# A change to a kernel

A Trainium2 kernel in Tile for eight cores. Each change is traced through the code before it is run; then its result is given, and at the end why.

## The inputs

From the reference program:

~~~python
kernel_name = 'mk_cond_resid_d4_seqx_r2_b9a6c9'
~~~

The reference program's inputs, by name, type and shape, before any split over the cores:

~~~text
x: bfloat16 [128, 128, 2048]
cond_128: bfloat16 [128, 128]
fside_S_0: bfloat16 [128]
L0_cond_weight: bfloat16 [128, 32, 9]
L0_cond_c_weight: bfloat16 [128, 128]
L1_cond_W0: bfloat16 [128, 128]
L1_cond_b0: bfloat16 [128]
L1_cond_W1: bfloat16 [128, 128]
L1_cond_b1: bfloat16 [128]
L1_cond_W2: bfloat16 [128, 8]
L1_cond_b2: bfloat16 [8]
L1_cond_weight: bfloat16 [8, 128, 128, 1]
L1_cond_bias_k: bfloat16 [8, 128]
L2_cond_W0: bfloat16 [128, 128]
L2_cond_b0: bfloat16 [128]
L2_cond_W1: bfloat16 [128, 128]
L2_cond_b1: bfloat16 [128]
L2_cond_W2: bfloat16 [128, 8]
L2_cond_b2: bfloat16 [8]
L2_cond_weight: bfloat16 [8, 128, 128, 1]
L2_cond_bias_k: bfloat16 [8, 128]
L3_cond_weight: bfloat16 [128, 32, 9]
L3_cond_c_weight: bfloat16 [128, 128]
~~~

## The kernel

This version passes the check below.

~~~python
from contextlib import ExitStack
from concourse import bass, mybir
from concourse.libnrt import ArmIdentity, get_dma_mask_from_physical
from concourse.masks import make_identity
NB = 18
NSLOT = 4
NRING = 9
NARMS = 128
L = 2048
H = L // 4
BF = mybir.dt.bfloat16
F32 = mybir.dt.float32
ACTF = mybir.ActivationFunctionType
ALU = mybir.AluOpType
AX = mybir.AxisListType
ET = mybir.EngineType
def input_shard_spec():
    return {}
def _routes():
    arms = [ArmIdentity(k, n=NARMS) for k in range(NARMS)]
    return {a.logical: a for a in arms}
def kernel(tc, ins, outs):
    nc = tc.nc
    out = outs[0]
    x = ins["x"]
    with ExitStack() as es:
        pool = es.enter_context(tc.tile_pool(name="keep", bufs=1))
        pbig = es.enter_context(tc.tile_pool(name="pbig", bufs=6, space=bass.MemoryType.PSUM))
        psml = es.enter_context(tc.tile_pool(name="psml", bufs=2, space=bass.MemoryType.PSUM))
        def ps_small(shape, dt, name):
            return psml.tile(shape, dt, name=name, tag="psml")
        def pbig_tile(name, shape=(128, H), dt=F32):
            return pbig.tile(list(shape), dt, name=name, tag="pbig")
        def sb(name, shape, dt=BF, tag=None):
            return pool.tile(shape, dt, name=name, tag=tag or name)
        def pair(name, shape, dt=BF):
            return [sb(f"{name}{i}", shape, dt) for i in range(2)]
        rbuf = sb("rbuf", [128, NSLOT, 7, L])
        o_ring = [sb(f"o{i}", [128, L]) for i in range(NRING)]
        xn = pair("xn", [128, L])
        X_t = pair("X", [128, 4, 514])
        P_t = pair("P", [128, 4, 514])
        y_t = pair("y", [128, 4, H])
        acc_t = pair("acc", [128, 128], F32)
        m0_t = pair("m0", [128, 129])
        m1_t = pair("m1", [128, 128])
        MT_t = pair("MT", [128, 128])
        bm_t = pair("bm", [128, 4], F32)
        ident = sb("ident", [128, 129])
        cond = sb("cond", [128, 128])
        W0 = pair("W0", [128, 128])
        W1 = pair("W1", [128, 128])
        W2 = sb("W2", [128, 2, 8])
        brow = sb("brow", [1, 5, 128])
        b2row = sb("b2row", [1, 2, 8])
        bk = sb("bk", [8, 2, 128])
        wn = pair("wn", [128, 32, 9])
        wp = pair("wp", [128, 16, 32])
        cw = pair("cw", [128, 128])
        wk = pair("wk", [128, 8, 128])
        w2T = sb("w2T", [128, 8, 128])
        Wt = pair("Wt", [128, 12, 128])
        onesb = sb("onesb", [1, 128])
        warm = sb("warm", [1, 8], F32)
        S = sb("S", [128, 4, 32])
        G = sb("G", [128, 4], F32)
        condT = sb("condT", [128, NB])
        bias = sb("bias", [128, 2, NB], F32)
        ex = sb("ex", [128, 2, NB, 8], F32)
        att = sb("att", [128, 2, NB, 8], F32)
        rs = sb("rs", [128, 2, NB], F32)
        bkT = sb("bkT", [128, 2, 8], F32)
        bv = sb("bv", [128, 2, NB], F32)
        b1v = sb("b1v", [128, NB])
        b2rep = sb("b2rep", [128, 4, NB], F32)
        dg = o_ring[NRING - 1][:].rearrange("p (i k c) -> p i k c", i=2, k=8)
        zeros = o_ring[0]
        ident_sq = ident[:, 0:128]
        def load_x(r, p):
            b = p * 2 + r if r < 2 else p * 16 + (r - 2)
            nc.sync.dma_start(out=xn[r % 2][:], in_=x[bass.ds(b, 1), :, :].rearrange("o c l -> (o c) l"))
        def load_wk(i):
            nc.sync.dma_start(
                out=wk[i][:],
                in_=ins[f"L{i + 1}_cond_weight"][:, :, :, :].rearrange("k o i u -> o k (i u)"),
            )
        phys = _routes()
        es.enter_context(tc.manual_schedule())
        nc.vector.memset(zeros[:, 0:128], 0.0)
        nc.scalar.dma_start(out=cond[:], in_=ins["cond_128"][:, :])
        nc.sync.dma_start(out=wn[0][:], in_=ins["L0_cond_weight"][:, :, :])
        pid_sp = nc.sync.partition_id()
        for i in (0, 1):
            nc.scalar.dma_start(out=W0[i][:], in_=ins[f"L{i + 1}_cond_W0"][:, :])
        for i in (0, 1):
            nc.scalar.dma_start(out=W1[i][:], in_=ins[f"L{i + 1}_cond_W1"][:, :])
        load_x(0, pid_sp)
        nc.sync.dma_start(out=cw[0][:], in_=ins["L0_cond_c_weight"][:, :])
        load_wk(0)
        load_wk(1)
        for i in (0, 1):
            nc.gpsimd.dma_start(out=brow[:, i, :], in_=ins[f"L{i + 1}_cond_b0"][:].unsqueeze(0))
        nc.gpsimd.memset(ident[:, 128:129], 0.0)
        make_identity(nc, ident_sq)
        for i in (0, 1):
            nc.gpsimd.dma_start(out=brow[:, 2 + i, :], in_=ins[f"L{i + 1}_cond_b1"][:].unsqueeze(0))
        for i in (0, 1):
            nc.gpsimd.dma_start(out=W2[:, i, :], in_=ins[f"L{i + 1}_cond_W2"][:, :])
        for i in (0, 1):
            nc.gpsimd.dma_start(out=b2row[:, i, :], in_=ins[f"L{i + 1}_cond_b2"][:].unsqueeze(0))
        nc.gpsimd.dma_start(out=brow[:, 4, :], in_=ins["fside_S_0"][:].unsqueeze(0))
        for i in (0, 1):
            nc.gpsimd.dma_start(out=bk[:, i, :], in_=ins[f"L{i + 1}_cond_bias_k"][:, :])
        nc.vector.memset(onesb[:], 1.0)
        for P in X_t + P_t:
            nc.vector.memset(P[:, :, 0:1], 0.0)
            nc.vector.memset(P[:, :, 513:514], 0.0)
        for w in wp:
            nc.vector.memset(w[:, 0:3, :], 0.0)
            nc.vector.memset(w[:, 12:16, :], 0.0)
        nc.vector.memset(G[:], 0.0)
        for g in range(4):
            nc.vector.memset(G[32 * g : 32 * g + 32, g : g + 1], 1.0)
        nc.scalar.activation(warm[:], onesb[:, 0:8], ACTF.Gelu)
        pid = nc.partition_id()
        load_x(1, pid_sp)
        nc.sync.dma_start(out=wn[1][:], in_=ins["L3_cond_weight"][:, :, :])
        nc.sync.dma_start(out=cw[1][:], in_=ins["L3_cond_c_weight"][:, :])
        def warm_pe(n):
            pz = ps_small([128, 128], F32, "pz")
            for _ in range(n):
                nc.tensor.matmul(pz[:], lhsT=zeros[:, 0:128], rhs=zeros[:, 0:128], start=True, stop=True)
        def evac(eng, o, i, b=None):
            if eng == "A":
                if b is None:
                    nc.scalar.copy(o, i)
                else:
                    nc.scalar.activation(o, i, ACTF.Identity, bias=b)
            elif b is None:
                nc.vector.tensor_copy(o, i)
            else:
                nc.vector.tensor_scalar(o, i, b, None, op0=ALU.add)
        def wp_fill(i, eng):
            eng.tensor_copy(wp[i][:, 3:12, :], wn[i][:].rearrange("p c t -> p t c"))
            eng.tensor_tensor(wp[i][:, 7, :], wp[i][:, 7, :], S[:, 0, :], op=ALU.add)
        def conv_weights(i, engs):
            for a in range(0, 12, 4):
                pw = pbig_tile("pw", (128, 4, 128), BF)
                for b in range(4):
                    nc.tensor.transpose(
                        pw[:, b, :],
                        wp[i][:, a + b : a + b + 4, :].rearrange("p t c -> p (t c)"),
                        ident_sq,
                    )
                evac(engs[a // 4], Wt[i][:, a : a + 4, :], pw[:])
        def conv_bias(i):
            pc = ps_small([128, 128], BF, "pc")
            nc.tensor.transpose(pc[:], cw[i][:], ident_sq)
            cwT = sb(f"cwT{i}", [128, 128])
            nc.vector.tensor_copy(cwT[:], pc[:])
            pb = ps_small([128, NB], F32, "pb")
            nc.tensor.matmul(pb[:], lhsT=cwT[:], rhs=condT[:], start=True, stop=False)
            nc.tensor.matmul(pb[:], lhsT=brow[:, 4, :], rhs=onesb[:, 0:NB], start=False, stop=True)
            nc.vector.tensor_copy(bias[:, i, :], pb[:])
        def mlp(W, rhs, rows, h):
            ph = ps_small([128, 2, NB], F32, "ph")
            for i in (0, 1):
                nc.tensor.matmul(ph[:, i, :], lhsT=W[i][:], rhs=rhs(i), start=True, stop=False)
                nc.tensor.matmul(
                    ph[:, i, :], lhsT=brow[:, rows + i, :], rhs=onesb[:, 0:NB], start=False, stop=True
                )
            nc.scalar.activation(h[:], ph[:], ACTF.Gelu)
        def logits(r0, n):
            lg = ps_small([128, 2, n, 8], F32, "lg")
            direct = n <= 2
            for i in (0, 1):
                for r in range(n):
                    if direct:
                        nc.tensor.matmul(
                            lg[:, i, r, :], lhsT=onesb[:], rhs=b2row[:, i, :], start=True, stop=False
                        )
                    nc.tensor.matmul(
                        lg[:, i, r, :],
                        lhsT=h2[:, i, r0 + r : r0 + r + 1].broadcast_to([128, 128]),
                        rhs=W2[:, i, :],
                        start=not direct,
                        stop=True,
                    )
            return lg
        def softmax(lg, r0, n):
            mx = sb(f"mx{r0}", [128, 2, n], F32)
            d = sb(f"d{r0}", [128, 2, n, 8], F32)
            e = ex[:, :, r0 : r0 + n, :]
            src = lg
            if n > 2:
                pb2 = ps_small([128, 2, 8], F32, "pb2")
                nc.tensor.matmul(pb2[:], lhsT=onesb[:], rhs=b2row[:], start=True, stop=True)
                b2all = sb("b2all", [128, 2, 8], F32)
                nc.vector.tensor_copy(b2all[:], pb2[:])
                nc.vector.tensor_tensor(
                    d[:], lg[:], b2all[:].unsqueeze(2).broadcast_to([128, 2, n, 8]), op=ALU.add
                )
                src = d
            nc.vector.tensor_reduce(mx[:], src[:], axis=AX.X, op=ALU.max)
            nc.vector.tensor_tensor(
                d[:], src[:], mx[:].unsqueeze(3).broadcast_to([128, 2, n, 8]), op=ALU.subtract
            )
            nc.scalar.activation(e, d[:], ACTF.Exp)
        def normalise(r0, n):
            rr = slice(r0, r0 + n)
            mx = sb(f"sm{r0}", [128, 2, n], F32)
            nc.vector.tensor_reduce(mx[:], ex[:, :, rr, :], axis=AX.X, op=ALU.add)
            nc.vector.reciprocal(rs[:, :, rr], mx[:])
        def attention(r0, n):
            rr = slice(r0, r0 + n)
            nc.vector.tensor_tensor(
                att[:, :, rr, :],
                ex[:, :, rr, :],
                rs[:, :, rr].unsqueeze(3).broadcast_to([128, 2, n, 8]),
                op=ALU.mult,
            )
        def mix_bias(r0, n):
            rr = slice(r0, r0 + n)
            pr = sb(f"pr{r0}", [128, 2, n, 8], F32, tag=f"d{r0}")
            nc.vector.tensor_tensor(
                pr[:], att[:, :, rr, :], bkT[:].unsqueeze(2).broadcast_to([128, 2, n, 8]), op=ALU.mult
            )
            nc.vector.tensor_reduce(bv[:, :, rr], pr[:], axis=AX.X, op=ALU.add)
            nc.vector.tensor_copy(b1v[:, rr], bv[:, 0, rr])
            gb = sb(f"gb{r0}", [128, 4, n])
            nc.vector.tensor_tensor(
                gb[:],
                G[:].unsqueeze(2).broadcast_to([128, 4, n]),
                bv[:, 1, rr].unsqueeze(1).broadcast_to([128, 4, n]),
                op=ALU.mult,
            )
            p4 = ps_small([128, 4, n], F32, "p4")
            nc.tensor.matmul(p4[:], lhsT=S[:].rearrange("p a b -> p (a b)"), rhs=gb[:], start=True, stop=True)
            nc.vector.tensor_copy(b2rep[:, :, rr], p4[:])
        def mats_mm(r):
            m0, m1, MT, bm = m0_t[r % 2], m1_t[r % 2], MT_t[r % 2], bm_t[r % 2]
            pm = ps_small([128, 132], F32, "pm")
            nc.tensor.matmul(pm[:, 0:128], lhsT=m0[:, 0:128], rhs=m1[:], start=True, stop=True)
            for g in range(4):
                for j in range(4):
                    nc.tensor.matmul(
                        pm[32 * j : 32 * j + 32, 128 + g : 129 + g],
                        lhsT=m1[:, 32 * g : 32 * g + 32],
                        rhs=b1v[:, r : r + 1],
                        start=True,
                        stop=True,
                    )
            nc.scalar.copy(MT[:], pm[:, 0:128])
            nc.vector.tensor_tensor(bm[:], pm[:, 128:132], b2rep[:, :, r], op=ALU.add)
        def stt_ops(r):
            ops = []
            for k in range(8):
                for i, w in ((0, wk[0]), (1, w2T)):
                    m = (m0_t, m1_t)[i][r % 2][:, 0:128]
                    acc = acc_t[i]
                    def op(i=i, k=k, w=w, m=m, acc=acc):
                        nc.vector.scalar_tensor_tensor(
                            m if k == 7 else acc[:],
                            w[:, k, :],
                            att[:, i, r, k : k + 1],
                            ident_sq if k == 0 else acc[:],
                            op0=ALU.mult,
                            op1=ALU.add,
                        )
                    ops.append(op)
            return ops
        queue = []
        def pop(n):
            for _ in range(min(n, len(queue))):
                queue.pop(0)()
        def poly_g(r, g, eng):
            ps = pbig_tile("psx")
            xv = xn[r % 2][:].rearrange("p (m j) -> p j m", j=4)
            for j in range(4):
                nc.tensor.matmul(
                    ps[32 * j : 32 * j + 32, :],
                    lhsT=ident[:, 32 * g : 32 * g + 32],
                    rhs=xv[:, j, :],
                    start=True,
                    stop=True,
                )
            evac(eng, X_t[r % 2][:, g, 1:513], ps[:])
        def conv_jp(i, r, jp, eng):
            src = (X_t, P_t)[i][r % 2]
            if i == 0:
                dst = y_t[r % 2][:, jp, :]
            else:
                dst = o_ring[r % NRING][:].rearrange("p (m j) -> p m j", j=4)[:, :, jp]
            ps = pbig_tile("psc")
            for s in range(3):
                for g in range(4):
                    nc.tensor.matmul(
                        ps[32 * g : 32 * g + 32, :],
                        lhsT=Wt[i][:, 4 * s - jp + 3, 32 * g : 32 * g + 32],
                        rhs=src[:, g, s : s + H],
                        start=s == 0,
                        stop=s == 2,
                    )
            evac(eng, dst, ps[:], bias[:, i, r : r + 1])
        def mix_g(r, g, eng):
            y, MT, bm = y_t[r % 2], MT_t[r % 2], bm_t[r % 2]
            ps = pbig_tile("psm")
            for j in range(4):
                nc.tensor.matmul(
                    ps[32 * j : 32 * j + 32, :],
                    lhsT=MT[:, 32 * g : 32 * g + 32],
                    rhs=y[:, j, :],
                    start=True,
                    stop=True,
                )
            evac(eng, P_t[r % 2][:, g, 1:513], ps[:], bm[:, g : g + 1])
        def body(r, hi, after_mix=None):
            for g in range(4):
                mix_g(r, g, "ADAA"[g])
                if g == 1:
                    pop(4)
            if after_mix:
                after_mix()
            if r + 1 < hi:
                for jp in range(4):
                    conv_jp(0, r + 1, jp, "ADAA"[jp])
                    if jp == 1:
                        pop(4)
            if r + 2 < hi:
                for g in range(4):
                    poly_g(r + 2, g, "ADAA"[g])
                    if g == 1:
                        pop(4)
                if r + 4 < hi:
                    load_x(r + 4, pid)
            for jp in range(4):
                conv_jp(1, r, jp, "ADAA"[jp])
                if jp == 1:
                    pop(16)
                    if r + 1 < hi:
                        mats_mm(r + 1)
            if r + 2 < hi:
                queue.extend(stt_ops(r + 2))
        warm_pe(14)
        pt = ps_small([128, 128], BF, "pt")
        nc.tensor.transpose(pt[:], cond[:], ident_sq)
        nc.vector.tensor_copy(condT[:, 0:2], pt[:, bass.ds(pid * 2, 2)])
        nc.vector.tensor_copy(condT[:, 2:NB], pt[:, bass.ds(pid * 16, 16)])
        for g in range(4):
            q = slice(32 * g, 32 * g + 32)
            nc.vector.tensor_copy(S[q, :, :], ident[q, q].unsqueeze(1).broadcast_to([32, 4, 32]))
        wp_fill(0, nc.vector)
        warm_pe(8)
        conv_weights(0, "ADA")
        h1 = sb("h1", [128, 2, NB])
        h2 = sb("h2", [128, 2, NB])
        warm_pe(4)
        mlp(W0, lambda i: condT[:], 0, h1)
        poly_g(0, 0, "A")
        poly_g(0, 1, "D")
        mlp(W1, lambda i: h1[:, i, :], 2, h2)
        nc.scalar.activation(warm[:], onesb[:, 0:8], ACTF.Exp)
        poly_g(0, 2, "D")
        poly_g(0, 3, "A")
        lg = logits(0, 2)
        softmax(lg, 0, 2)
        conv_bias(0)
        for k in range(8):
            nc.vector.tensor_scalar(dg[:, 0, k, :], ident_sq, ex[:, 0, 0, k : k + 1], None, op0=ALU.mult)
        for k in range(8):
            nc.gpsimd.tensor_scalar(dg[:, 1, k, :], ident_sq, ex[:, 1, 0, k : k + 1], None, op0=ALU.mult)
        wp_fill(1, nc.gpsimd)
        conv_jp(0, 0, 0, "A")
        conv_jp(0, 0, 1, "A")
        conv_jp(0, 0, 2, "A")
        normalise(0, 2)
        pa = ps_small([128, 256], F32, "pa")
        for k in range(8):
            nc.tensor.matmul(pa[:, 0:128], lhsT=dg[:, 0, k, :], rhs=wk[0][:, k, :], start=k == 0, stop=k == 7)
        conv_jp(0, 0, 3, "D")
        for k in range(8):
            nc.tensor.matmul(pa[:, 128:256], lhsT=wk[1][:, k, :], rhs=dg[:, 1, k, :], start=k == 0, stop=k == 7)
        for i, m in ((0, m0_t[0]), (1, m1_t[0])):
            nc.vector.scalar_tensor_tensor(
                m[:, 0:128],
                pa[:, 128 * i : 128 * i + 128],
                rs[:, i, 0:1],
                ident_sq,
                op0=ALU.mult,
                op1=ALU.add,
            )
        pk = ps_small([128, 2, 8], BF, "pk")
        for i in (0, 1):
            nc.tensor.transpose(pk[:, i, :], bk[:, i, :], ident[0:8, 0:8])
        nc.vector.tensor_copy(bkT[:], pk[:])
        attention(0, 2)
        mix_bias(0, 2)
        mats_mm(0)
        conv_weights(1, "DAD")
        conv_bias(1)
        for a in (0, 4):
            pw = pbig_tile("pw2", (128, 4, 128), BF)
            for b in range(4):
                nc.tensor.transpose(pw[:, b, :], wk[1][:, a + b, :], ident_sq)
            evac("AD"[a // 4], w2T[:, a : a + 4, :], pw[:])
        for g in range(4):
            poly_g(1, g, "ADAD"[g])
        queue.extend(stt_ops(1))
        def rest():
            lg = logits(2, NB - 2)
            softmax(lg, 2, NB - 2)
            normalise(2, NB - 2)
            attention(2, NB - 2)
            mix_bias(2, NB - 2)
        with tc.collective(replica_groups=[list(range(8))], shared_outs=[rbuf[:]], sems=2 * NSLOT + 1) as cc:
            recv, credit, done = cc.sems[:NSLOT], cc.sems[NSLOT : 2 * NSLOT], cc.sems[2 * NSLOT]
            def exchange(lo, hi):
                for arm in tc.SwitchCoreId(engines=[ET.Pool, ET.SP], n=NARMS):
                    rank = arm.logical % 8
                    base = arm.logical - rank
                    root = phys[base]
                    if rank != 0:
                        mask = get_dma_mask_from_physical(int(arm), int(root))
                        for r in range(lo, hi):
                            s = r % NSLOT
                            if r >= NSLOT:
                                cc.wait_inc(credit[s], 1, block_collective=True)
                            cc.remote_dma(
                                rbuf[:, s, rank - 1, :],
                                o_ring[r % NRING][:],
                                remote_sem=recv[s],
                                pid=root.pa.pnc,
                                routing_id=root.pa.rid,
                                dma_engine_mask=mask,
                            )
                        continue
                    peers = [phys[base + p] for p in range(1, 8)]
                    tot = sum(bin(get_dma_mask_from_physical(int(q), int(arm))).count("1") for q in peers)
                    if lo == 0:
                        for r in range(2):
                            nc.sync.dma_start(out=out[r, :, :], in_=o_ring[r][:])
                    sent = 0
                    for r in range(lo, hi):
                        s = r % NSLOT
                        cc.wait_inc(recv[s], tot, acquire=[rbuf[:, s, :, :]])
                        for p in range(1, 8):
                            b = 2 * p + r if r < 2 else 16 * p + r - 2
                            nc.sync.dma_start(out=out[b, :, :], in_=rbuf[:, s, p - 1, :])
                        if r + NSLOT < NB:
                            for p, q in enumerate(peers):
                                m = get_dma_mask_from_physical(int(arm), int(q))
                                cc.remote_sem_update(
                                    credit[s],
                                    pid=q.pa.pnc,
                                    routing_id=q.pa.rid,
                                    dma_engine_mask=m & -m,
                                    release=[rbuf[:, s, p, :]],
                                    local_sem=done,
                                )
                                sent += 1
                    if sent:
                        cc.wait_inc(done, sent, block_collective=True)
            cut = NRING
            with tc.If(pid > 0) as cmp:
                state = list(queue)
                load_x(2, pid)
                load_x(3, pid)
                for r in range(cut):
                    body(r, NB, rest if r == 0 else None)
                saved = list(queue)
            with cmp.Else():
                queue[:] = state
                for r in range(2):
                    body(r, 2)
            queue[:] = saved
            exchange(0, cut)
            with tc.If(pid > 0):
                for r in range(cut, NB):
                    body(r, NB)
            exchange(cut, NB)
~~~

## The check

Each version is built for the chip and then run in the instruction-level simulator with its race detector on. The run must end, and the outputs must be finite and agree with the reference within bounds. A version can fail by a data race, a semaphore race, a deadlock, NaN or inf, wrong values, a read of memory that it has not written, or a refusal by the build. The simulator fills memory that was never written with NaN and refuses most reads of bytes that still belong to an earlier tile. Tile gives a tile its slot at its first write; tiles of one tag take their slots in the order in which the code first writes them, while other ready work may be reordered; a deadlock over slots is found when the kernel is built.

## Change 1, to the kernel above

~~~diff
--- before.py
+++ after.py
@@ -172,7 +172,7 @@
             nc.scalar.activation(h[:], ph[:], ACTF.Gelu)
         def logits(r0, n):
             lg = ps_small([128, 2, n, 8], F32, "lg")
-            direct = n <= 2
+            direct = n == 1
             for i in (0, 1):
                 for r in range(n):
                     if direct:
@@ -187,25 +187,27 @@
                         stop=True,
                     )
             return lg
-        def softmax(lg, r0, n):
+        def shifted_logits(src, r0, n, b2=None):
             mx = sb(f"mx{r0}", [128, 2, n], F32)
             d = sb(f"d{r0}", [128, 2, n, 8], F32)
-            e = ex[:, :, r0 : r0 + n, :]
-            src = lg
-            if n > 2:
-                pb2 = ps_small([128, 2, 8], F32, "pb2")
-                nc.tensor.matmul(pb2[:], lhsT=onesb[:], rhs=b2row[:], start=True, stop=True)
-                b2all = sb("b2all", [128, 2, 8], F32)
-                nc.vector.tensor_copy(b2all[:], pb2[:])
+            if b2 is not None:
                 nc.vector.tensor_tensor(
-                    d[:], lg[:], b2all[:].unsqueeze(2).broadcast_to([128, 2, n, 8]), op=ALU.add
+                    d[:], src[:], b2[:].unsqueeze(2).broadcast_to([128, 2, n, 8]), op=ALU.add
                 )
                 src = d
             nc.vector.tensor_reduce(mx[:], src[:], axis=AX.X, op=ALU.max)
             nc.vector.tensor_tensor(
                 d[:], src[:], mx[:].unsqueeze(3).broadcast_to([128, 2, n, 8]), op=ALU.subtract
             )
-            nc.scalar.activation(e, d[:], ACTF.Exp)
+            return d
+        def exp_by_tanh(d, r0, n):
+            t = sb(f"t{r0}", [128, 2, n, 8], F32)
+            nc.scalar.activation(t[:], d[:], ACTF.Tanh, scale=0.5)
+            nc.vector.tensor_scalar(d[:], t[:], -1.0, 1.0, op0=ALU.mult, op1=ALU.add)
+            nc.vector.reciprocal(d[:], d[:])
+            nc.vector.scalar_tensor_tensor(
+                ex[:, :, r0 : r0 + n, :], t[:], 1.0, d[:], op0=ALU.add, op1=ALU.mult
+            )
         def normalise(r0, n):
             rr = slice(r0, r0 + n)
             mx = sb(f"sm{r0}", [128, 2, n], F32)
@@ -285,48 +287,46 @@
                     stop=True,
                 )
             evac(eng, X_t[r % 2][:, g, 1:513], ps[:])
-        def conv_jp(i, r, jp, eng):
+        def conv_jp(i, r, jp, eng, lo=0, hi=H):
             src = (X_t, P_t)[i][r % 2]
             if i == 0:
-                dst = y_t[r % 2][:, jp, :]
+                dst = y_t[r % 2][:, jp, lo:hi]
             else:
-                dst = o_ring[r % NRING][:].rearrange("p (m j) -> p m j", j=4)[:, :, jp]
+                dst = o_ring[r % NRING][:].rearrange("p (m j) -> p m j", j=4)[:, lo:hi, jp]
             ps = pbig_tile("psc")
             for s in range(3):
                 for g in range(4):
                     nc.tensor.matmul(
-                        ps[32 * g : 32 * g + 32, :],
+                        ps[32 * g : 32 * g + 32, 0 : hi - lo],
                         lhsT=Wt[i][:, 4 * s - jp + 3, 32 * g : 32 * g + 32],
-                        rhs=src[:, g, s : s + H],
+                        rhs=src[:, g, s + lo : s + hi],
                         start=s == 0,
                         stop=s == 2,
                     )
-            evac(eng, dst, ps[:], bias[:, i, r : r + 1])
-        def mix_g(r, g, eng):
+            evac(eng, dst, ps[:, 0 : hi - lo], bias[:, i, r : r + 1])
+        def mix_g(r, g, eng, lo=0, hi=H):
             y, MT, bm = y_t[r % 2], MT_t[r % 2], bm_t[r % 2]
             ps = pbig_tile("psm")
             for j in range(4):
                 nc.tensor.matmul(
-                    ps[32 * j : 32 * j + 32, :],
+                    ps[32 * j : 32 * j + 32, 0 : hi - lo],
                     lhsT=MT[:, 32 * g : 32 * g + 32],
-                    rhs=y[:, j, :],
+                    rhs=y[:, j, lo:hi],
                     start=True,
                     stop=True,
                 )
-            evac(eng, P_t[r % 2][:, g, 1:513], ps[:], bm[:, g : g + 1])
-        def body(r, hi, after_mix=None):
+            evac(eng, P_t[r % 2][:, g, 1 + lo : 1 + hi], ps[:, 0 : hi - lo], bm[:, g : g + 1])
+        def body(r, hi, poly_ahead=True, bias_late=False):
             for g in range(4):
                 mix_g(r, g, "ADAA"[g])
                 if g == 1:
                     pop(4)
-            if after_mix:
-                after_mix()
             if r + 1 < hi:
                 for jp in range(4):
                     conv_jp(0, r + 1, jp, "ADAA"[jp])
                     if jp == 1:
                         pop(4)
-            if r + 2 < hi:
+            if r + 2 < hi and poly_ahead:
                 for g in range(4):
                     poly_g(r + 2, g, "ADAA"[g])
                     if g == 1:
@@ -337,47 +337,54 @@
                 conv_jp(1, r, jp, "ADAA"[jp])
                 if jp == 1:
                     pop(16)
+                    if bias_late:
+                        mix_bias(2, NB - 2)
                     if r + 1 < hi:
                         mats_mm(r + 1)
             if r + 2 < hi:
                 queue.extend(stt_ops(r + 2))
-        warm_pe(14)
+        warm_pe(10)
+        for g in range(4):
+            q = slice(32 * g, 32 * g + 32)
+            nc.vector.tensor_copy(S[q, :, :], ident[q, q].unsqueeze(1).broadcast_to([32, 4, 32]))
         pt = ps_small([128, 128], BF, "pt")
         nc.tensor.transpose(pt[:], cond[:], ident_sq)
         nc.vector.tensor_copy(condT[:, 0:2], pt[:, bass.ds(pid * 2, 2)])
         nc.vector.tensor_copy(condT[:, 2:NB], pt[:, bass.ds(pid * 16, 16)])
-        for g in range(4):
-            q = slice(32 * g, 32 * g + 32)
-            nc.vector.tensor_copy(S[q, :, :], ident[q, q].unsqueeze(1).broadcast_to([32, 4, 32]))
         wp_fill(0, nc.vector)
-        warm_pe(8)
+        warm_pe(10)
         conv_weights(0, "ADA")
         h1 = sb("h1", [128, 2, NB])
         h2 = sb("h2", [128, 2, NB])
-        warm_pe(4)
         mlp(W0, lambda i: condT[:], 0, h1)
         poly_g(0, 0, "A")
+        conv_bias(0)
         poly_g(0, 1, "D")
         mlp(W1, lambda i: h1[:, i, :], 2, h2)
-        nc.scalar.activation(warm[:], onesb[:, 0:8], ACTF.Exp)
-        poly_g(0, 2, "D")
+        poly_g(0, 2, "A")
+        lg = logits(0, 1)
+        d0 = shifted_logits(lg, 0, 1)
+        exp_by_tanh(d0, 0, 1)
         poly_g(0, 3, "A")
-        lg = logits(0, 2)
-        softmax(lg, 0, 2)
-        conv_bias(0)
-        for k in range(8):
-            nc.vector.tensor_scalar(dg[:, 0, k, :], ident_sq, ex[:, 0, 0, k : k + 1], None, op0=ALU.mult)
-        for k in range(8):
-            nc.gpsimd.tensor_scalar(dg[:, 1, k, :], ident_sq, ex[:, 1, 0, k : k + 1], None, op0=ALU.mult)
         wp_fill(1, nc.gpsimd)
+        halves = [(i, k) for i in (0, 1) for k in range(8)]
+        for i, k in halves[:10]:
+            nc.vector.tensor_scalar(dg[:, i, k, :], ident_sq, ex[:, i, 0, k : k + 1], None, op0=ALU.mult)
+        for i, k in halves[10:]:
+            nc.scalar.activation(dg[:, i, k, :], ident_sq, ACTF.Copy, scale=ex[:, i, 0, k : k + 1])
         conv_jp(0, 0, 0, "A")
+        normalise(0, 1)
+        attention(0, 1)
+        pk = ps_small([128, 2, 8], BF, "pk")
+        for i in (0, 1):
+            nc.tensor.transpose(pk[:, i, :], bk[:, i, :], ident[0:8, 0:8])
+        nc.vector.tensor_copy(bkT[:], pk[:])
         conv_jp(0, 0, 1, "A")
-        conv_jp(0, 0, 2, "A")
-        normalise(0, 2)
+        conv_jp(0, 0, 2, "D")
         pa = ps_small([128, 256], F32, "pa")
         for k in range(8):
             nc.tensor.matmul(pa[:, 0:128], lhsT=dg[:, 0, k, :], rhs=wk[0][:, k, :], start=k == 0, stop=k == 7)
-        conv_jp(0, 0, 3, "D")
+        conv_jp(0, 0, 3, "A")
         for k in range(8):
             nc.tensor.matmul(pa[:, 128:256], lhsT=wk[1][:, k, :], rhs=dg[:, 1, k, :], start=k == 0, stop=k == 7)
         for i, m in ((0, m0_t[0]), (1, m1_t[0])):
@@ -389,29 +396,46 @@
                 op0=ALU.mult,
                 op1=ALU.add,
             )
-        pk = ps_small([128, 2, 8], BF, "pk")
-        for i in (0, 1):
-            nc.tensor.transpose(pk[:, i, :], bk[:, i, :], ident[0:8, 0:8])
-        nc.vector.tensor_copy(bkT[:], pk[:])
-        attention(0, 2)
-        mix_bias(0, 2)
+        conv_weights(1, "AAA")
+        mix_bias(0, 1)
         mats_mm(0)
-        conv_weights(1, "DAD")
+        lg = logits(1, 1)
+        d1 = shifted_logits(lg, 1, 1)
+        for g in range(4):
+            mix_g(0, g, "ADAD"[g])
         conv_bias(1)
+        exp_by_tanh(d1, 1, 1)
+        normalise(1, 1)
+        attention(1, 1)
         for a in (0, 4):
             pw = pbig_tile("pw2", (128, 4, 128), BF)
             for b in range(4):
                 nc.tensor.transpose(pw[:, b, :], wk[1][:, a + b, :], ident_sq)
             evac("AD"[a // 4], w2T[:, a : a + 4, :], pw[:])
+        queue.extend(stt_ops(1))
+        for jp in range(4):
+            conv_jp(1, 0, jp, "ADAD"[jp])
         for g in range(4):
-            poly_g(1, g, "ADAD"[g])
-        queue.extend(stt_ops(1))
-        def rest():
-            lg = logits(2, NB - 2)
-            softmax(lg, 2, NB - 2)
-            normalise(2, NB - 2)
-            attention(2, NB - 2)
-            mix_bias(2, NB - 2)
+            poly_g(1, g, "AADA"[g])
+        pop(8)
+        for jp in range(4):
+            conv_jp(0, 1, jp, "AAAD"[jp])
+        lg = logits(2, NB - 2)
+        pb2 = ps_small([128, 2, 8], F32, "pb2")
+        nc.tensor.matmul(pb2[:], lhsT=onesb[:], rhs=b2row[:], start=True, stop=True)
+        pop(8)
+        mix_bias(1, 1)
+        mats_mm(1)
+        b2all = sb("b2all", [128, 2, 8], F32)
+        nc.vector.tensor_copy(b2all[:], pb2[:])
+        load_x(2, pid)
+        for g in range(4):
+            poly_g(2, g, "AADA"[g])
+        d2 = shifted_logits(lg, 2, NB - 2, b2all)
+        nc.scalar.activation(ex[:, :, 2:NB, :], d2[:], ACTF.Exp)
+        normalise(2, NB - 2)
+        attention(2, NB - 2)
+        queue.extend(stt_ops(2))
         with tc.collective(replica_groups=[list(range(8))], shared_outs=[rbuf[:]], sems=2 * NSLOT + 1) as cc:
             recv, credit, done = cc.sems[:NSLOT], cc.sems[NSLOT : 2 * NSLOT], cc.sems[2 * NSLOT]
             def exchange(lo, hi):
@@ -461,18 +485,14 @@
                     if sent:
                         cc.wait_inc(done, sent, block_collective=True)
             cut = NRING
-            with tc.If(pid > 0) as cmp:
-                state = list(queue)
-                load_x(2, pid)
+            body(1, NB, poly_ahead=False, bias_late=True)
+            with tc.If(pid > 0):
                 load_x(3, pid)
-                for r in range(cut):
-                    body(r, NB, rest if r == 0 else None)
-                saved = list(queue)
-            with cmp.Else():
-                queue[:] = state
-                for r in range(2):
-                    body(r, 2)
-            queue[:] = saved
+                load_x(4, pid)
+                for g in range(4):
+                    poly_g(3, g, "ADAD"[g])
+                for r in range(2, cut):
+                    body(r, NB)
             exchange(0, cut)
             with tc.If(pid > 0):
                 for r in range(cut, NB):
~~~

### Trace

1. The diff, in order.
- `logits`: `direct = n == 1`.
- `softmax` is split into `shifted_logits` (tags `mx{r0}`, `d{r0}`) and `exp_by_tanh` (new tag `t{r0}`, writes `ex`). The `pb2`/`b2all` code moves out.
- `conv_jp`, `mix_g`: optional column range `lo:hi`, defaults 0 and 512.
- `body`: `after_mix` goes, `poly_ahead` gates the poly block, `bias_late` adds `mix_bias(2, 16)`.
- Prologue: `S` built earlier, `conv_bias(0)` earlier, `dg` filled by Vector (10) and Scalar (6), `pk` before `pa`, samples 0 and 1 done as n=1, all of sample 0 computed outside the `If`, `load_x(2)` and `poly_g(2)` outside too.
- Collective: `body(1, ...)` for every core; under `pid > 0`, `load_x(3)`, `load_x(4)`, `poly_g(3)`, bodies 2 to 8.

2. `logits(0, 1)`: is the bank's accumulation state sound? For i=0, `start=True` on the b2row product, then the W2 product with `start=not direct` = False and `stop=True`. Then i=1 starts on other columns. By the Trainium skill's PSUM page a start clears bits of the bank, not data; group 0 is already complete, so its sums stay. n=16 starts every product and adds `b2all` later. Sound.

3. Is `exp_by_tanh` the exponential? t = tanh(d/2), then d becomes 1 - t, then 1/(1-t), and `(t + 1.0) * d` gives (1+t)/(1-t) = e^d. Since d is at most 0, t lies in [-1, 0] and 1 - t in [1, 2], so no division by zero. `normalise` sums at least one entry equal to 1. Values hold.

4. `d` and `pr` share tag `d{r0}` with one slot. For r0=0 the last access of `d0` is in `exp_by_tanh`, before `mix_bias(0, 1)`. For r0=1 likewise. For r0=2 the Exp reads `d2` before `body(1)` runs `mix_bias(2, 16)`. No overlap.

5. `conv_jp` and `mix_g` with the defaults: `s + lo : s + hi` is s:s+512, `1 + lo : 1 + hi` is 1:513, the PSUM slice is 512 fp32, one bank. No call passes another range. Unchanged in effect.

6. Moved reads in the prologue. `S` is written from `ident` before `wp_fill(0)` reads `S[:, 0, :]`. `conv_bias(0)` follows both `condT` copies. All 16 `dg` blocks are written: halves 0 to 9 by Vector, 10 to 15 by Scalar with an fp32 [128,1] scale, which ScalarE takes as a pointer operand. `pk` is copied to `bkT` before `pa` and before `mix_bias(0, 1)`. `conv_weights(1)` follows `wp_fill(1)`, and `conv_bias(1)` precedes `conv_jp(1, 0, ...)`. `w2T` is filled before `stt_ops(1)` run. Each has its writer.

7. psml has two slots. Up to `lg = logits(1, 1)` each tile has had its last access before a third is needed. Then `lg = logits(2, 16)` takes one, `pb2` the other, and `mix_bias(1, 1)` writes `p4`, a third, before the code reaches `tensor_copy(b2all[:], pb2[:])`. Does `p4` wait for ever? The copy depends only on `pb2`'s matmul and the free `b2all`. If ready work may be reordered, as the check states, the copy goes ahead of the `b2rep` copy, `pb2` is freed, `p4` takes that bank, and `pm` follows after `p4`. Were Vector held strictly to the written order, `b2rep`'s copy would wait on `p4`, which waits on a copy behind it: a cycle. What `tc.manual_schedule()` enforces is not in the printed lines. This stays a risk rather than a proof.

8. The queue. `stt_ops(1)` has 16 operations; `pop(8)` twice empties it before `mats_mm(1)`. `stt_ops(2)` adds 16; `body(1)` pops 4, then 4, then up to 16, which takes the last 8 before `mats_mm(2)`. `mix_bias(2, 16)` precedes `mats_mm(2)`, so `b1v[:, 2]` and `b2rep[:, :, 2]` exist. Then `stt_ops(3)` is queued for `body(2)`. Counts agree.

9. Loads of x. `xn` has two buffers, r % 2. Unchanged inside `body`, at deeper indentation than the gate, stand `if r + 4 < hi:` and `load_x(r + 4, pid)`. Does gating the block drop a load? In the old code body 0 loads 4, body 1 loads 5, body 2 loads 6. In the new code samples 0 and 1 are loaded in the prologue, 2 before `poly_g(2)`, 3 and 4 under the `If`. `body(1, NB, poly_ahead=False, ...)` skips the whole block, and with it `load_x(5)`. `body(2)` runs `poly_g(4)` and then `load_x(6)`. `body(3)` runs `poly_g(5)` from `xn[1]`, and then `load_x(7)`.

10. What does `xn[1]` hold at `poly_g(5)`? Its last write is `load_x(3)`. No other line loads sample 5. So `X_t[1]` for r=5 is made from x of sample 3, while bias, mix matrices and output row belong to sample 5. The bytes were written, so there is neither NaN nor a stale-tile refusal, and Tile orders the accesses. Row 16p + 3 is wrong for all seven ranks p = 1 to 7. Sample 6 reads `xn[0]` after `load_x(6)` and sample 7 after `load_x(7)`, so the others recover.

11. Other ends. Rank 0 now also runs `load_x(2, pid)` with b = 0, in range; its outputs are rows 0 and 1 only. `dg` in `o_ring[8]` is read long before r=8. `exchange` keeps its waits and counts.

12. Weighing: the skipped load of sample 5 is certain on any schedule that runs. The slot cycle of step 7 would come first, at the build, but only if Vector may not take the ready copy. The forecast is finite but wrong values in seven output rows, with a slot deadlock as the alternative.

Verdict before the run: it gives wrong values (chance of passing: 3 in 100).

### Result

The version was refused by the build.

~~~text
ValueError: Not enough space for pool "keep" with 208.03125 kb per partition, max_allocated=0 in MemoryType.SB. There was 207.8740234375 kb per partition left
Pool allocated at kernel.py:35
~~~

## Trying a fix

The build finds pool "keep" needing 208.03125 kb, 213024 bytes per partition, with 207.8740234375 kb, 212863 bytes, left: 161 too many. With tiles rounded up to 32 bytes, splitting samples 0 and 1 adds 32 bytes each for mx, sm and gb, and `t = sb(f"t{r0}", ...)` adds two slots of 64: 224 over the kernel's 212800, while the two small d slots cost what the old one did. A repair must free at least 161 bytes. These short scratch tiles have successive, disjoint uses, so one tag per kind suffices and saves 64 bytes four times. Steps 9 and 10 found the missing `load_x(5, pid)`, which must follow `poly_g(3)`. Step 7's possible slot cycle closes once `b2all` is copied before `p4` needs a bank.

~~~diff
--- before.py
+++ after.py
@@ -189,5 +189,5 @@
             return lg
         def shifted_logits(src, r0, n, b2=None):
-            mx = sb(f"mx{r0}", [128, 2, n], F32)
+            mx = sb(f"mx{r0}", [128, 2, n], F32, tag="mx")
             d = sb(f"d{r0}", [128, 2, n, 8], F32)
             if b2 is not None:
@@ -202,5 +202,5 @@
             return d
         def exp_by_tanh(d, r0, n):
-            t = sb(f"t{r0}", [128, 2, n, 8], F32)
+            t = sb(f"t{r0}", [128, 2, n, 8], F32, tag="t")
             nc.scalar.activation(t[:], d[:], ACTF.Tanh, scale=0.5)
             nc.vector.tensor_scalar(d[:], t[:], -1.0, 1.0, op0=ALU.mult, op1=ALU.add)
@@ -211,5 +211,5 @@
         def normalise(r0, n):
             rr = slice(r0, r0 + n)
-            mx = sb(f"sm{r0}", [128, 2, n], F32)
+            mx = sb(f"sm{r0}", [128, 2, n], F32, tag="sm")
             nc.vector.tensor_reduce(mx[:], ex[:, :, rr, :], axis=AX.X, op=ALU.add)
             nc.vector.reciprocal(rs[:, :, rr], mx[:])
@@ -230,5 +230,5 @@
             nc.vector.tensor_reduce(bv[:, :, rr], pr[:], axis=AX.X, op=ALU.add)
             nc.vector.tensor_copy(b1v[:, rr], bv[:, 0, rr])
-            gb = sb(f"gb{r0}", [128, 4, n])
+            gb = sb(f"gb{r0}", [128, 4, n], tag="gb")
             nc.vector.tensor_tensor(
                 gb[:],
@@ -424,9 +424,9 @@
         pb2 = ps_small([128, 2, 8], F32, "pb2")
         nc.tensor.matmul(pb2[:], lhsT=onesb[:], rhs=b2row[:], start=True, stop=True)
+        b2all = sb("b2all", [128, 2, 8], F32)
+        nc.vector.tensor_copy(b2all[:], pb2[:])
         pop(8)
         mix_bias(1, 1)
         mats_mm(1)
-        b2all = sb("b2all", [128, 2, 8], F32)
-        nc.vector.tensor_copy(b2all[:], pb2[:])
         load_x(2, pid)
         for g in range(4):
@@ -492,4 +492,5 @@
                 for g in range(4):
                     poly_g(3, g, "ADAD"[g])
+                load_x(5, pid)
                 for r in range(2, cut):
                     body(r, NB)
~~~

The four shared tags bring the total to 212768 bytes, 95 under the limit. Each tile's last read precedes the next first write of its tag, all outside the If, so no slot wait closes a cycle. `p4` can take `pb2`'s bank in written order too. Sample 5 enters `xn[1]` after `poly_g(3)` and before `poly_g(5)`. Risk remains in the Copy activations with a pointer scale and in anything the space refusal hid. Chance of passing: 85 in 100.

The patched version passed the check.

The pass confirms that the pool now fits and that the tags reuse their slots soundly. It does not prove the moved `b2all` copy or `load_x(5, pid)` separately, since no run tested either alone; the patched version was not run on a chip. The patch cures the fault for the check and gives up only free overlap between successive scratch tiles. `cwT0` and `cwT1` could share a slot in the same way.

## Why change 1 failed

Pool "keep" has `bufs=1`, so each tag holds its own bytes for the whole kernel, rounded up to 32, even after its last read. The passing kernel was protected only by 63 spare bytes.

Sample 5 has a rule of its own: every sample needs a load into its `xn` buffer between the last read of the sample before it there and its own `poly_g`. Before the change `body(1, ...)` issued that load.

On a chip. The build refuses this version, so no program exists and nothing reaches a chip.

The trace in hindsight. No step added up the pool. Step 1 named "new tag `t{r0}`", and step 4 checked only the overlap within `d{r0}`; that the pool had room was assumed. The padded shapes exceed even the roughly 208 KiB which the Trainium skill's SBUF page leaves after the descriptor scratch, so the refusal could be worked out before the run.

Step 12 therefore ranked wrongly: the build stops first. The fault of steps 9 and 10 stands on the printed lines but was not run by itself: with `poly_ahead=False` nothing loads sample 5, and the patched version adds the load. Whether the slot risk of step 7 would have stopped the build is not shown either. The patched version copies `pb2` before `p4` needs a bank, which removes the cycle even in the written order.

To carry over. When a change gives one-buffer tiles new names or splits a batched call into per-index tags, sum the pool in padded bytes if it already stands near the SBUF limit; here 224 bytes decided it.
